# A change to a kernel

A Trainium2 kernel in raw Bass. Each change is traced through the code before it is run; then its result is given, and at the end why.

## The inputs

From the reference program:

~~~python
kernel_name = 'mk_conv_preact_d4_conv_nchw48_r2_64373b'
~~~

The reference program's inputs, by name, type and shape:

~~~text
x: float32 [4, 48, 128, 128]
L0_conv_qkv_w: float32 [144, 48, 1, 1]
L0_conv_dw_w: float32 [144, 1, 3, 3]
L0_conv_proj_w: float32 [48, 48, 1, 1]
L0_conv_temperature: float32 [1, 1, 1]
L1_conv_down_w: float32 [48, 48, 5]
L1_conv_down_b: float32 [48]
L1_conv_right_w: float32 [48, 48, 5]
L1_conv_right_b: float32 [48]
L1_conv_left_w: float32 [48, 48, 5]
L1_conv_left_b: float32 [48]
L2_conv_down_w: float32 [48, 48, 5]
L2_conv_down_b: float32 [48]
L2_conv_right_w: float32 [48, 48, 5]
L2_conv_right_b: float32 [48]
L2_conv_left_w: float32 [48, 48, 5]
L2_conv_left_b: float32 [48]
L3_conv_W1: float32 [48, 16]
L3_conv_b1: float32 [16]
L3_conv_gamma: float32 [8]
L3_conv_beta: float32 [8]
L3_conv_dw_w: float32 [8, 1, 3, 3]
L3_conv_dw_b: float32 [8]
L3_conv_pw_w: float32 [8, 8, 1, 1]
L3_conv_pw_b: float32 [8]
L3_conv_W2: float32 [8, 48]
L3_conv_b2: float32 [48]
~~~

## The kernel

This version passes the check below. Parts that the changes do not touch are left out, as marked.

~~~python
import itertools
from contextlib import ExitStack
import concourse.bass as bass
from concourse import mybir
ALU = mybir.AluOpType
ACT = mybir.ActivationFunctionType
AX = mybir.AxisListType.X
F32 = mybir.dt.float32
ds = bass.ds
NB, C, H, W = 4, 48, 128, 128
HALF = 64
P = HALF + C
LO, HI = slice(0, C), slice(HALF, P)
K2, J2 = H // 2, W // 2
SUB = K2 * J2
IMG = 2 * SUB
COLS = NB * IMG
BN = 512
# ... lines 19 to 21 left out
IN_ROWS = 16
IN_COLS = IN_ROWS * W
LOADS = H // IN_ROWS
BLK = 8
NBLK = K2 // BLK
ZSUB = (BLK + 2) * J2
PAIRS = 4 * NBLK
QK = 2 * C
# ... lines 30 to 34 left out
GAP = 6
HELD = 2 * (K2 // 8) - GAP
TOK = 48
# ... lines 38 to 43 left out
WQ = 16
NQ = W // WQ
LN_EPS = 1e-5
TWO = 2
FOUR = 4
# ... lines 49 to 58 stand in the diff
N_BAND = G * 3 * 5
# ... lines 60 to 64 left out
        self.eng, self.sem, self.links, self.turn = eng, sem, 0, None
# ... lines 66 to 70 left out
    def link(self, ins):
        ins.then_inc(self.sem, 1)
        self.links += 1
        self.eng.wait_ge(self.sem, self.links if self.turn is None else self.turn * self.rate + self.links)
def build(nc, x, qkv_t, v_w, dw_t, dw_v, proj_t, temp, scan_w, scan_b,
          w1, b1, gamma, beta, gdw, gdw_b, gpw_t, gpw_b, w2, b2,
          ident_c, group_half_c, group_flat_c, saved, flat, out):
    with ExitStack() as ctx:
        def sb(name, shape):
            return ctx.enter_context(nc.sbuf_tensor(name, shape, F32))
        def sem(name):
            return ctx.enter_context(nc.semaphore(name))
        image = sb("image", [128, COLS])
        identp = sb("identp", [128, 130])
        group_half = sb("group_half", [P, P])
# ... lines 86 to 91 left out
        gn_var = sb("gn_var", [128, NB])
        gn_std = sb("gn_std", [128, NB])
# ... lines 94 to 100 stand in the diff
        ident = identp[:, 1:129]
        one_row = ident[0:P, ONE:ONE + 1]
        image_l = image[0:P, :].rearrange("p (g s k j b) -> p g s k j b", g=2, s=2, k=K2, b=2)
        image_n = image[0:P, :].rearrange("p (g n b) -> p g b n", g=2, b=2)
        def cut(at, dims, parts=128):
            n = 1
            for m in dims:
                n *= m
            v = work[0:parts, at:at + n]
            if len(dims) == 2:
                v = v.rearrange("p (a b) -> p a b", a=dims[0])
# ... lines 112 to 138 stand in the diff
        v_sb, proj_sb, logits, probs, probs_n, mix_t = (cut(at + i * C, [C], C) for i in range(6))
        ones = cut(at + 6 * C, [C])
        at += 7 * C
        dwv_sb, temp_sb, col = cut(at, [9], C), cut(at + 9, [1], C), cut(at + 10, [8], QK)
# ... lines 143 to 155 stand in the diff
        back = kept + [cut(at - 256 - CHUNK, [CHUNK], P)]
        swap_tmp = cut(at - 256, [2, 64, 2], P)
# ... lines 158 to 161 left out
        at = 1024 + G * GW
# ... lines 163 to 169 left out
        at = WORK - KEPT * CHUNK
# ... lines 171 to 185 left out
        bank = [ctx.enter_context(nc.psum_tensor(f"bank{i}", [128, 512], F32)) for i in range(8)]
        bank_gram, bank_small, bank_wt = bank[2], bank[3], bank[4]
        bank_out = bank[5:7]
# ... lines 189 to 191 left out
        s_gate_w = sem("s_gate_w")
# ... lines 193 to 197 left out
        s_zero = sem("s_zero")
        s_border = sem("s_border")
        s_load = [sem(f"s_load{i}") for i in range(FOUR)]
        s_split = sem("s_split")
        s_stat = sem("s_stat")
# ... lines 203 to 206 left out
        s_gn = sem("s_gn")
# ... lines 208 to 213 stand in the diff
        s_square = sem("s_square")
        s_norm_sum = sem("s_norm_sum")
        s_sm_v = sem("s_sm_v")
        s_sm_a = sem("s_sm_a")
        s_sm_t = sem("s_sm_t")
        s_outw = sem("s_outw")
        s_conv = sem("s_conv")
        s_x1 = sem("s_x1")
        s_save = sem("s_save")
        s_raw = [sem(f"s_raw{i}") for i in range(SAVES)]
        s_keep = [sem(f"s_keep{g}") for g in range(2)]
        s_scan_w = sem("s_scan_w")
        s_scan_c = sem("s_scan_c")
# ... lines 227 to 264 left out
        def own_wait(eng, semaphore, value):
            if isinstance(value, int):
                eng.wait_ge(semaphore, value)
                return
            value = eng.compute_val(value)
            eng.wait_ge(s_gap, 2)
            eng.wait_ge(semaphore, value)
# ... lines 272 to 276 left out
        def piece(buf, t):
# ... lines 278 to 281 left out
            return buf.rearrange("p (s n) -> p s n", s=2)
        def summed(t):
# ... lines 284 to 290 stand in the diff
            if t == 0:
# ... lines 292 to 296 left out
        def send_rows(queue, t, parity):
            g, n = t // NBLK, t % NBLK
            for i in range(2):
                queue.dma_start(lines[parity, 2 * g + i, :, n * BLK:(n + 1) * BLK, :],
                                rows_home(t)[(LO, HI)[parity], i, :].rearrange("p (k w) -> p k w", k=BLK))\
                    .then_inc(s_flat[g][i] if n else s_first[g], 16)
# ... lines 303 to 322 stand in the diff
                           (b2_col[LO, :], b2.rearrange("(c o) -> c o", o=1)),
# ... lines 324 to 329 left out
            for c in range(G):
                gate_consts.append((pwr_sb[c * WQ:(c + 1) * WQ, :], gpw_t[c].partition_broadcast(WQ)))
                gate_consts.append((turned_norm[c * WQ:(c + 1) * WQ, 0:1], gamma[c:c + 1].partition_broadcast(WQ)))
# ... lines 333 to 368 stand in the diff
            def bring(t):
                g, n = t // NBLK, t % NBLK
                for half, rows in enumerate((LO, HI)):
                    src = saved[0][half].rearrange("c (g s n) -> c g s n", g=2, s=2)
# ... lines 373 to 439 left out
        def _(pool):
            pool_chain = Chain(pool, s_pool)
            def ms(v, value):
                pool_chain.link(nc.gpsimd.memset(v, value))
# ... lines 444 to 446 left out
            for m in range(2):
# ... lines 448 to 474 stand in the diff
                        continue
                    pool.wait_ge(s_norm_sum, TWO + n)
# ... lines 477 to 540 left out
            for b in range(1, NB):
                pool.wait_ge(s_tok[b], 16)
                pool.wait_ge(s_gn, 7 + b // 2)
                for j in range(3):
                    xn = toks[:, b, j * CHUNK:(j + 1) * CHUNK]
                    nc.gpsimd.tensor_scalar(xn, xn, gn_scale[:, b:b + 1], tok_shift[:, b, j:j + 1],
                                            ALU.mult, ALU.add).then_inc(s_xn, 1)
        @block.scalar
# ... lines 549 to 556 stand in the diff
                act.dma_start(dst, src).then_inc(s_const, 16)
            def split(c):
                m, b, k0 = c % FOUR, c // LOADS, c % LOADS * BLK
                act.wait_ge(s_load[m], 16 * (c // FOUR + 1))
                for q, lanes, dst in ((1, C, HI), (0, HALF, slice(0, HALF))):
                    at = m // 2 * HALF
                    src = in_bufs[m % 2][at:at + lanes, :].rearrange("p (k s j q) -> p s k j q", k=BLK, s=2, j=J2)
                    last = nc.scalar.copy(image_l[dst, b // 2, :, k0:k0 + BLK, :, b % 2], src[:, :, :, :, q])
                last.then_inc(s_split, 1)
            for c in range(LOADS):
                split(c)
            def deviation(r, c0=0, c1=NB, parts=128):
# ... lines 569 to 593 stand in the diff
            def exponentials(b):
                act.wait_ge(s_sm_v, 5 * b + 3)
# ... lines 596 to 648 stand in the diff
                src = summed(t) if layer else piece(image, t).rearrange("p s (n b) -> p b s n", b=2)
                dst = piece(image, t).rearrange("p s (n b) -> p b s n", b=2)
                for i in range(2):
                    b = t // NBLK * 2 + i
# ... lines 653 to 663 stand in the diff
                    return v.rearrange("p g k j b -> p g (k j) b")
                own_wait(act, s_swap, n + 1)
                nc.scalar.copy(swap_tmp[HI], part(LO, 1)).then_inc(s_swap, 1)
                own_wait(act, s_swap, n + 2)
# ... lines 668 to 767 left out
        def _(pe):
            mm = nc.tensor.matmul
            def group_sums(r, parts, groups, c0=0, c1=NB, which=(0, 1)):
                for i in which:
                    pe.wait_ge(s_gn_v, 3 * r + 1 + i)
                    mm(bank_gn[0:parts, i * NB + c0:i * NB + c1], groups, (mean_var[:, :, 0], gn_sq[:, :])[i][0:parts, c0:c1],
                       start=True, stop=True).then_inc(s_gn_mm, 1)
# ... lines 775 to 801 stand in the diff
                def gram_pair(i):
                    pe.wait_ge(s_qk_sb, pairs + (i + 1 + TWO))
                    if i == 0:
                        gram_free()
                    for c in range(2):
                        v = qk_sb[i % 2][:, c * 2 * QK:(c + 1) * 2 * QK]
                        last = mm(bank_gram[0:QK, 0:QK], v[:, 0:QK], v[:, QK:2 * QK], start=(i == 0 and c == 0),
                                  stop=(i == PAIRS - 1 and c == 1))
                    last.then_inc(s_gram, 1)
                for i in range(PAIRS + 1):
                    if i < PAIRS:
                        conv_pair(i)
                    if i:
                        gram_pair(i - 1)
                    if i in slots:
                        slots[i]()
            def norm_sums(b):
                pe.wait_ge(s_sm_v, 5 * b + 1)
                pe.wait_ge(s_norm_sum, TWO + (b + 1) * PAIRS)
                sums = norm_sum[b % 2].rearrange("p (c t s k) -> p c t s k", c=2, t=2, s=2)
                for n, (c, s) in enumerate(itertools.product(range(2), range(2))):
                    mm(bank_small[0:C, 0:C], ones, sums[:, c, 1, s, :], start=(n == 0), stop=(n == 3))
                for n, (c, s) in enumerate(itertools.product(range(2), range(2))):
                    mm(bank_small[0:C, C:C + 1], sums[:, c, 0, s, :], ones[:, 0:1], start=(n == 0), stop=(n == 3))
                for s in range(2):
                    last = mm(bank_small[0:C, 128:128 + C], ident[0:QK, s * C:(s + 1) * C],
# ... lines 828 to 880 stand in the diff
                wt = scan_wt[:, 3 * layer + kind]
                if scan == 0 and at and at % 16 == 0:
                    pe.wait_ge(s_ready, layer * (NBLK - 1) + at // 16)
                for g in range(2):
                    pe.wait_ge(s_state[g], done + (layer * (PASSES * STEPS + 1) + 1))
                    src = line(g, along_w, at)
# ... lines 887 to 1000 left out
        def _(dve):
# ... lines 1002 to 1052 left out
            v.memset(gn_var[:, :], 1.0).then_inc(s_stat, 1)
            dve.wait_ge(s_const, 16 * N_CONST)
            link(v.tensor_scalar(live_row[:, :], one_row, -1.0, 1.0, ALU.mult, ALU.add))
# ... lines 1056 to 1069 stand in the diff
                for s in range(2):
                    at = s * SUB + c % LOADS * BN
                    b = c // LOADS
                    last = take_stats(P, b, c % LOADS * 2 + s, image_n[:, b // 2, b % 2, at:at + BN])
                last.then_inc(s_stat, 1)
            for c in range(LOADS):
                x_stats(c)
# ... lines 1077 to 1084 stand in the diff
                dve.wait_ge(s_gram, pairs + (i + 1))
                v.tensor_copy(qk_sb[i % 2], bank[i % 2][:, 0:4 * QK]).then_inc(s_qk_sb, 1)
                dve.wait_ge(s_norm_sum, pairs + (i + 1))
                dve.wait_ge(s_qk_sb, pairs + (i + 1 + TWO))
                v.tensor_tensor(square[i % 2], qk_sb[i % 2], qk_sb[i % 2], ALU.mult).then_inc(s_square, 1)
            def softmax_step(b, t):
# ... lines 1091 to 1105 left out
                elif t == 3:
                    dve.wait_ge(s_sm_a, 2 * b + 2)
                    link(v.reciprocal(col[0:C, 7:8], col[0:C, 6:7]))
                    v.tensor_scalar(probs_n, probs, col[0:C, 7:8], None, ALU.mult).then_inc(s_sm_v, 1)
                elif t == 4:
                    dve.wait_ge(s_sm_t, 3 * b + 2)
                    v.tensor_copy(mix_t, bank_small[0:C, 64:64 + C]).then_inc(s_sm_v, 1)
# ... lines 1113 to 1132 stand in the diff
                    dve.wait_ge(s_conv, b * 2 * NBLK + 2 * n + (2 * NBLK + sub + 1))
                    if staged is not None:
                        dve.wait_ge(s_stage, staged)
                    dst = image_n[:, b // 2, b % 2, ds(sub * SUB + n * BN, BN)]
                    v.tensor_tensor(dst, dst, bank_out[sub][0:P, :], ALU.add).then_inc(s_x1, 1)
                    dve.wait_ge(s_x1, b * 2 * NBLK + 2 * n + (sub + 1 + TWO))
                    last = take_stats(P, b, 2 * n + sub, dst)
# ... lines 1140 to 1175 stand in the diff
                    softmax_step(NB - 1, t)
                if n >= NBLK - 3:
# ... lines 1178 to 1185 stand in the diff
                _, at = step_at(forward, n)
                src = (at - 1) % H if ahead else at
# ... lines 1188 to 1358 left out
    half = np.concatenate([np.arange(C) // 3, np.full(HALF - C, -1), np.arange(C) // 3])
# ... lines 1360 to 1384 left out
    saved = [nc.dram_tensor(f"saved{i}", (2, C, COLS), F32).ap() for i in range(2)]
    flat = nc.dram_tensor("flat_rows", (NB, C * H * W), F32).ap()
    out = nc.dram_tensor("out_0", (NB, C, H, W), F32, kind="ExternalOutput").ap()
    build(nc, saved=saved, flat=flat, out=out, **aps)
    r = run(nc, [{f"in_{k}": t for k, t in arrays.items()}], core_ids=[0])
    return r.results[0]["out_0"]
~~~

## The check

Each version is built for the chip and then run in the instruction-level simulator with its race detector on. The run must end, and the outputs must be finite and agree with the reference within bounds. A version can fail by a data race, a semaphore race, a deadlock, NaN or inf, wrong values, a read of memory that it has not written, or a refusal by the build. The simulator fills memory that was never written with NaN and refuses most reads of bytes that still belong to an earlier tile. The race detector takes semaphore waits and drains, with what follows from them, as order. Queue order serves between TensorE's matmuls and transposes, except in the row-tile case below; on another engine it does not order a compute instruction's write after an earlier compute instruction's read, whatever the distance. It also counts as data races, when nothing orders them, two engines on one PSUM bank and 32-partition quadrant, reads included; two matmuls from different row tiles of one tiling mode into one bank and quadrant; and two Pool instructions in which different Q7 cores both read or both write the same 16 partitions, the cores being counted from each operand's start partition. A wait on an engine's compute instruction covers its earlier compute instructions. Most reads of SBUF or PSUM bytes last written under another tensor's name are refused, padding included.

## Change 1, to the kernel above

~~~diff
--- before.py
+++ after.py
@@ -49,10 +49,13 @@
 ONE = C
 X_STATS = 1 + NB * LOADS
 SLOTS = (0, 2, 5, 8, 11, 14)
-N_CONST = 10
+N_CONST = 15
+BLOCKS = 2 * NB * NBLK
+Z_BUFS = 3
+TAIL = 2 * C // 3
 SAVES = 4
 KEPT = 5
-WORK = 13904
+WORK = 13952
 SLICE = 6
 N_GATE = 7 + 4 * G
 N_SCAN_DMA = 6 * 2 + 6 * 10
@@ -94,7 +97,8 @@
         gn_scale = sb("gn_scale", [128, NB])
         gn_shift = sb("gn_shift", [128, NB])
         live_row = sb("live_row", [P, 1])
-        scan_wt = sb("scan_wt", [P, 6, 3, P])
+        scan_area = sb("scan_area", [128, IN_COLS])
+        scan_wt = scan_area[0:P, 0:18 * P].rearrange("p (t m c) -> p t m c", t=6, m=3)
         band = sb("band", [128, 3 * G, 128])
         gates = sb("gates", [128, 8 * G + 9 * G])
         work = sb("work", [128, WORK])
@@ -112,27 +116,33 @@
             elif len(dims) == 3:
                 v = v.rearrange("p (a b c) -> p a b c", a=dims[0], b=dims[1])
             return v
-        in_bufs = [band[:, :, :].rearrange("p a b -> p (a b)")[:, 0:IN_COLS], cut(WORK - IN_COLS, [IN_COLS])]
-        rows_in = [b[0:P, :] for b in in_bufs]
-        blk_z = [cut(i * 2 * ZSUB, [2 * ZSUB], P) for i in range(2)]
-        blk_n = [cut((2 + i) * 2 * ZSUB, [2 * ZSUB], P) for i in range(2)]
-        blk_2 = [r.rearrange("p (e s n) -> p e s n", e=2, s=2) for r in rows_in]
-        at = 8 * ZSUB
-        qkv_sb = cut(at, [3 * C], P)
+        in_bufs = [band[:, :, :].rearrange("p a b -> p (a b)")[:, 0:IN_COLS], scan_area[:, :]]
+        blk_z = [cut(i * 2 * ZSUB, [2 * ZSUB]) for i in range(Z_BUFS)]
+        at = Z_BUFS * 2 * ZSUB
+        blk_2 = [cut(at + i * 4 * BN, [4 * BN], 96).rearrange("p (e s n) -> p e s n", e=2, s=2) for i in range(2)]
+        at += 8 * BN
+        qkv_sb = cut(at, [3 * C])
         at += 3 * C
-        qk_w = [cut(at + i * 6 * QK, [3, 2 * QK], P) for i in range(2)]
-        qk_w_taps = [w.rearrange("p d (t s c) -> p d t s c", t=2, s=2) for w in qk_w]
-        at += 12 * QK
-        qk_w2 = cut(at, [2, QK], P)
+        qkv_2 = cut(at, [QK], 96)
+        at += QK
+        qk_w = cut(at, [3, 2 * QK])
+        qk_w_taps = qk_w.rearrange("p d (t s c) -> p d t s c", t=2, s=2)
+        at += 6 * QK
+        qk_w2 = cut(at, [2, QK], 96)
         at += 2 * QK
-        v_taps = cut(at, [9, P], C)
-        at += 9 * P
-        out_w = [cut(at + i * 3 * P, [3, P], P) for i in range(2)]
-        at += 6 * P
-        out_w2 = cut(at, [2, C], P)
+        v_taps = cut(at, [9, 128], C)
+        at += 9 * 128
+        v_taps2 = cut(at, [2, 96], C)
+        at += 2 * 96
+        out_w = cut(at, [3, QK])
+        out_w_sides = out_w.rearrange("p d (s c) -> p d s c", s=2)
+        at += 3 * QK
+        out_w2 = cut(at, [2, C], 96)
         at += 2 * C
-        dw_sb = cut(at, [9, 3 * C], P)
-        at += 27 * C
+        dw_sb = cut(at, [9, 3 * C])
+        qk_sb = [cut(at + i * 4 * QK, [4 * QK]) for i in range(2)]
+        square = [cut(at + (2 + i) * 4 * QK, [4 * QK]) for i in range(2)]
+        at += 16 * QK
         gram = cut(at, [QK], QK)
         norms_sq, norms_sb = cut(at + QK, [C + 1], C), cut(at + QK + C + 1, [C + 1], C)
         at += 2 * QK + 2
@@ -143,13 +153,9 @@
         at += 18
         zero_row = cut(at, [J2], P)
         at += J2
-        qk_sb = [cut(at + i * 4 * C * 2, [4 * C * 2]) for i in range(2)]
-        at += 16 * C
-        square = [cut(at + i * 4 * QK, [4 * QK]) for i in range(2)]
-        at += 8 * QK
         band_tail = band[:, :, :].rearrange("p a b -> p (a b)")[:, IN_COLS:]
         norm_sum = [band_tail[:, i * 4 * QK:(i + 1) * 4 * QK] for i in range(2)]
-        assert at <= WORK - IN_COLS, at
+        assert at <= WORK, at
         nat = cut(0, [CHUNK], P)
         at = WORK - KEPT * CHUNK
         kept = [cut(at + i * CHUNK, [CHUNK], P) for i in range(KEPT)]
@@ -208,6 +214,8 @@
         s_wts = sem("s_wts")
         s_stage = sem("s_stage")
         s_pack = sem("s_pack")
+        s_pack_a = sem("s_pack_a")
+        s_fill = [sem(f"s_fill{i}") for i in range(Z_BUFS)]
         s_qk = sem("s_qk")
         s_qk_sb = sem("s_qk_sb")
         s_gram = sem("s_gram")
@@ -284,7 +292,7 @@
             return piece(image if t < HELD else back[t % GAP], t).rearrange("p s (n b) -> p b s n", b=2)
         def unsaved(eng, layer, t):
             if layer == 0:
-                eng.wait_ge(*((s_save, 32) if t < NBLK else (s_raw[t % NBLK // 2], 32)))
+                eng.wait_ge(*((s_save, 16 * 2 * 8) if t < NBLK else (s_raw[t % NBLK // 2], 32)))
             elif t < HELD:
                 eng.wait_ge(s_keep[t // NBLK], 32 * (NBLK, HELD - NBLK)[t // NBLK])
         def rows_home(t):
@@ -303,20 +311,55 @@
         def hidden_views(i):
             return (hid[:, i * 512:(i + 1) * 512].rearrange("p (g t c) -> p t g c", g=4, t=4),
                     bank[2 + i][:, :].rearrange("p (t g c) -> p t g c", t=4, g=4))
-        TAPS = [(LO, 0, 0, 1), (LO, 1, 0, 0), (HI, 0, 0, 2), (HI, 1, 0, 1), (LO, 1, 1, 2), (HI, 0, 1, 0)]
+        def conv_block(b, n):
+            return n if b == 0 else NBLK + (b - 1) * 2 * NBLK + n
+        def out_block(b, n):
+            return 2 * NBLK + b * 2 * NBLK + n if b < NB - 1 else BLOCKS - NBLK + n
+        def block_used(eng, g):
+            phase, n = divmod(g - NBLK, NBLK)
+            if phase % 2 and phase > 0 or phase == 2 * NB - 2:
+                eng.wait_ge(s_conv, 2 * NBLK + phase // 2 * 2 * NBLK + 2 * (n + 1))
+            else:
+                eng.wait_ge(s_qk, 4 + (phase // 2 + 1 if phase >= 0 else 0) * PAIRS + 4 * (n + 1))
+        GAPS = [(slice(C, HALF), slice(HALF + TAIL, P), 1, 0), (slice(P, 128), slice(TAIL, C), 0, 1)]
+        def quarter(m, dy, side):
+            part = (slice(HALF, HALF + TAIL), slice(0, TAIL))[side]
+            if dy == 1:
+                rows = blk_z[m][part, :].rearrange("p (s n) -> p s n", s=2)[:, :, J2:(BLK + 1) * J2]
+            else:
+                at = (dy // 2 + 1) * J2
+                rows = blk_z[m][part, at:at + 2 * (ZSUB - J2)].rearrange("p (s n) -> p s n", s=2)[:, ::-1, 0:BLK * J2]
+            cols = (slice(0, J2 - 1), slice(1, J2))[side]
+            return rows.rearrange("p s (k j) -> p s k j", j=J2)[:, :, :, cols]
+        def packed(m, dy, side):
+            rows = blk_2[m][dy * TAIL:(dy + 1) * TAIL, side].rearrange("p s (k j) -> p s k j", j=J2)
+            return rows[:, :, :, (slice(1, J2), slice(0, J2 - 1))[side]]
+        TAPS = [(slice(TAIL, HALF), 0, 0), (LO, 0, 1), (LO, 1, 0), (slice(HALF + TAIL, 128), 1, 2), (HI, 0, 2), (HI, 1, 1)]
         def conv_rows(sub):
             return [(0, 1, -1), (1, 0, 0), (2, 1, 0)] if sub == 0 else [(0, 0, 0), (1, 1, 0), (2, 0, 1)]
         @block.sync
         def _(sp):
             rows = x.rearrange("b c h w -> b c (h w)")
             sp.wait_ge(s_gap, 2)
-            with sp.Fori(0, NB) as b:
-                with sp.Fori(0, LOADS // FOUR) as q:
-                    for m in range(FOUR):
-                        sp.wait_ge(s_split, b * LOADS + q * FOUR + m + 1)
-                        src = rows[ds(b, 1), :, ds(q * FOUR * IN_COLS + m * IN_COLS, IN_COLS)]
-                        sp.dma_start(in_bufs[m % 2][(LO, HI)[m // 2], :],
-                                     src.rearrange("b c n -> (b c) n")).then_inc(s_load[m], 16)
+            def load(c):
+                m, b, k = c % FOUR, c // LOADS, c % LOADS
+                sp.wait_ge(s_split, c + 1)
+                sp.dma_start(in_bufs[m % 2][m // 2 * HALF:m // 2 * HALF + C, :],
+                             rows[b, :, k * IN_COLS:(k + 1) * IN_COLS]).then_inc(s_load[m], 16)
+            def fill(g):
+                m = g % Z_BUFS
+                sp.wait_ge(s_stage, g + 1)
+                for gap, channels, to, of in GAPS:
+                    dst, src = (blk_z[m][r, J2:J2 + 2 * (BLK + 1) * J2].rearrange("p (k j) -> p k j", j=J2)
+                                for r in (gap, channels))
+                    sp.dma_start(dst[:, :, to:to + J2 - 1], src[:, :, of:of + J2 - 1]).then_inc(s_fill[m], 16)
+            for c in range(3 * FOUR):
+                load(c)
+            for g in range(NBLK):
+                fill(g)
+                if 1 <= g < 6:
+                    for c in range(FOUR * (g + 2), FOUR * (g + 3)):
+                        load(c)
             gate_consts = [(gdw_sb, gdw.partition_broadcast(128)), (gam_sb, gamma.partition_broadcast(128)),
                            (bet_sb, beta.partition_broadcast(128)), (dwb_sb, gdw_b.partition_broadcast(128)),
                            (pwb_sb, gpw_b.partition_broadcast(128)),
@@ -333,36 +376,45 @@
                 gate_consts.append((turned_norm[c * WQ:(c + 1) * WQ, 1:2], beta[c:c + 1].partition_broadcast(WQ)))
                 gate_consts.append((w2r_sb[c * WQ:(c + 1) * WQ, :], w2[c].partition_broadcast(WQ)))
             assert len(gate_consts) == N_GATE
-            for dst, src in gate_consts:
-                sp.dma_start(dst, src).then_inc(s_gate_w, 16)
+            for g in range(NBLK, 2 * NBLK):
+                fill(g)
+                for dst, src in gate_consts[(g - NBLK) * 5:(g - NBLK + 1) * 5]:
+                    sp.dma_start(dst, src).then_inc(s_gate_w, 16)
             sp.wait_ge(s_b2_spread, 16 * 8)
             sp.dma_start(b2_tok[:, :], spread.rearrange("(p j) -> p j", j=3)).then_inc(s_b2_tok, 16)
-            sp.wait_ge(s_scan_w, 1)
-            n_dma = 0
-            for t in range(6):
+            def scan_weights(t):
                 for cols in (LO, HI):
                     sp.dma_start(scan_wt[ONE:ONE + 1, t, 1, cols], scan_b[:, t:t + 1].rearrange("c o -> o c"),
                                  allow_slow_non_contiguous=True).then_inc(s_scan_c, 16)
-                    n_dma += 1
-            for t in range(6):
-                for qi, rows in enumerate((LO, HI)):
+                for qi, part in enumerate((LO, HI)):
                     for qo, cols in enumerate((LO, HI)):
-                        shifts = [m for m in (-1, 0, 1) if 0 <= 2 * m + qi - qo + 2 < 5]
-                        for m in shifts:
-                            sp.dma_start(scan_wt[rows, t, m + 1, cols],
-                                         scan_w[t][:, 2 * m + qi - qo + 2, :]).then_inc(s_scan_c, 16)
-                            n_dma += 1
-            assert n_dma == N_SCAN_DMA
-            sp.wait_ge(s_x1, TWO + 2 * 2 * NBLK)
-            for half, rows in enumerate((LO, HI)):
-                sp.dma_start(saved[0][half, :, 0:2 * IMG], image[rows, 0:2 * IMG]).then_inc(s_save, 16)
-            for i in range(SAVES):
-                sp.wait_ge(s_x1, TWO + (NB - 1) * 2 * NBLK + (i + 1) * 2 * NBLK // SAVES)
-                for half, rows in enumerate((LO, HI)):
-                    dst, src = (v.rearrange("p (s n) -> p s n", s=2)[:, :, i * IMG // SAVES:(i + 1) * IMG // SAVES]
-                                for v in (saved[0][half, :, 2 * IMG:], image[rows, 2 * IMG:]))
-                    sp.dma_start(dst, src).then_inc(s_raw[i], 16)
-            sp.wait_ge(s_save, 32)
+                        for m in (-1, 0, 1):
+                            if 0 <= 2 * m + qi - qo + 2 < 5:
+                                sp.dma_start(scan_wt[part, t, m + 1, cols],
+                                             scan_w[t][:, 2 * m + qi - qo + 2, :]).then_inc(s_scan_c, 16)
+            for g in range(2 * NBLK, 4 * NBLK):
+                fill(g)
+                if 3 * NBLK <= g < 3 * NBLK + 6:
+                    if g == 3 * NBLK:
+                        sp.wait_ge(s_scan_w, 1)
+                    scan_weights(g - 3 * NBLK)
+            halves_in = [image[part, :].rearrange("p (g s n) -> p g s n", g=2, s=2) for part in (LO, HI)]
+            halves_out = [saved[0][half].rearrange("c (g s n) -> c g s n", g=2, s=2) for half in range(2)]
+            def keep(g, cols, signal):
+                for half in range(2):
+                    sp.dma_start(halves_out[half][:, g, :, cols], halves_in[half][:, g, :, cols]).then_inc(signal, 16)
+            for g in range(4 * NBLK, 7 * NBLK):
+                fill(g)
+                if g >= 5 * NBLK and g % 2:
+                    sp.wait_ge(s_x1, TWO + 2 * 2 * NBLK)
+                    i = (g - 5 * NBLK) // 2
+                    keep(0, slice(i * IMG // 8, (i + 1) * IMG // 8), s_save)
+            for g in range(7 * NBLK, BLOCKS):
+                fill(g)
+                for i in {4: (0,), 6: (1,), 7: (2, 3)}.get(g - 7 * NBLK, ()):
+                    sp.wait_ge(s_x1, TWO + (NB - 1) * 2 * NBLK + (i + 1) * 2 * NBLK // SAVES)
+                    keep(1, slice(i * IMG // SAVES, (i + 1) * IMG // SAVES), s_raw[i])
+            sp.wait_ge(s_save, 16 * 2 * 8)
             for i in range(SAVES):
                 sp.wait_ge(s_raw[i], 32)
             sp.wait_ge(s_back_gap, GAP)
@@ -448,27 +500,24 @@
                 nc.gpsimd.memset(in_bufs[m][32:HALF, :], 0.0)
                 nc.gpsimd.memset(in_bufs[m][96:128, :], 0.0).then_inc(s_gap, 1)
             pool.wait_ge(s_gap, 2)
+            ms(qk_w, 0.0)
+            ms(ones, 1.0)
+            nc.gpsimd.memset(out_w, 0.0).then_inc(s_zero, 1)
+            pool.wait_ge(s_zero, 1)
+            ms(zero_row, 0.0)
+            for m in range(Z_BUFS):
+                nc.gpsimd.memset(blk_z[m], 0.0).then_inc(s_border, 1)
             for m in range(2):
-                ms(blk_n[m], 0.0)
-                nc.gpsimd.memset(blk_z[m], 0.0).then_inc(s_border, 1)
-                pool.wait_ge(s_border, m + 1)
-            ms(ones, 1.0)
-            ms(zero_row, 0.0)
-            ms(qk_w[0], 0.0)
-            ms(qk_w[1], 0.0)
-            ms(qk_w2, 0.0)
-            ms(v_taps, 0.0)
-            ms(out_w[0], 0.0)
-            ms(out_w2, 0.0)
-            nc.gpsimd.memset(out_w[1], 0.0).then_inc(s_zero, 1)
-            pool.wait_ge(s_zero, 1)
-            nc.gpsimd.memset(scan_wt[:, :, :, :], 0.0).then_inc(s_scan_w, 1)
-            pool.wait_ge(s_scan_w, 1)
+                nc.gpsimd.memset(blk_2[m], 0.0).then_inc(s_border, 1)
+            pool.wait_ge(s_border, Z_BUFS + 2)
             for b in range(NB):
                 for i in range(PAIRS):
                     n = b * PAIRS + i
                     pool.wait_ge(s_square, n + 1)
                     if i == 0:
+                        if b == 1:
+                            pool.wait_ge(s_split, FOUR + NB * LOADS)
+                            nc.gpsimd.memset(scan_wt, 0.0).then_inc(s_scan_w, 1)
                         if b >= 2:
                             pool.wait_ge(s_sm_t, 3 * (b - 2) + 1)
                         nc.gpsimd.tensor_copy(norm_sum[b % 2], square[i % 2]).then_inc(s_norm_sum, 1)
@@ -549,8 +598,11 @@
         def _(act):
             consts = [(identp[:, :], ident_c), (group_half[:, :], group_half_c),
                       (qkv_sb[LO, :], qkv_t), (qkv_sb[HI, :], qkv_t),
-                      (dw_sb[LO].rearrange("p a b -> p (a b)"), dw_t.partition_broadcast(C)),
-                      (dw_sb[HI].rearrange("p a b -> p (a b)"), dw_t.partition_broadcast(C)),
+                      (qkv_sb[C:HALF, :], qkv_t[TAIL:C, :]), (qkv_sb[P:128, :], qkv_t[TAIL:C, :]),
+                      (qkv_2[0:TAIL, :], qkv_t[0:TAIL, 0:QK]), (qkv_2[TAIL:2 * TAIL, :], qkv_t[0:TAIL, 0:QK]),
+                      (qkv_2[2 * TAIL:3 * TAIL, :], qkv_t[0:TAIL, 0:QK]),
+                      (dw_sb[0:HALF].rearrange("p a b -> p (a b)"), dw_t.partition_broadcast(HALF)),
+                      (dw_sb[HALF:128].rearrange("p a b -> p (a b)"), dw_t.partition_broadcast(HALF)),
                       (v_sb, v_w), (dwv_sb, dw_v), (proj_sb, proj_t), (temp_sb, temp.partition_broadcast(C))]
             assert len(consts) == N_CONST
             for dst, src in consts:
@@ -569,25 +621,28 @@
                 act.wait_ge(s_gn_v, 3 * r + 3)
                 nc.scalar.activation(gn_std[0:parts, c0:c1], gn_var[0:parts, c0:c1], ACT.Sqrt).then_inc(s_gn_std, 1)
             deviation(0, 0, 1)
-            def stage(b, n, m):
+            def stage(g):
+                phase, n = divmod(g - NBLK, NBLK)
+                b = phase // 2 + (phase % 2 == 0) if phase < 2 * NB - 2 else NB - 1
+                b, m = max(b, 0), g % Z_BUFS
                 for sub in range(2):
                     kk0, rows = 1 - sub, BLK + 1
-                    top = isinstance(n, int) and n == 0 and sub == 1
-                    bottom = isinstance(n, int) and n == NBLK - 1 and sub == 0
+                    top, bottom = n == 0 and sub == 1, n == NBLK - 1 and sub == 0
                     if top or bottom:
                         o = sub * ZSUB + (0 if top else BLK + 1) * J2
-                        nc.scalar.copy(blk_z[m][:, o:o + J2], zero_row)
-                        nc.scalar.copy(blk_n[m][:, o:o + J2], zero_row)
+                        nc.scalar.copy(blk_z[m][0:P, o:o + J2], zero_row)
                         rows = BLK
                         kk0 += top
-                    for buf, part, d, e in ((blk_z, slice(0, P), (0, J2), (0, J2)),
-                                            (blk_n, LO, (0, J2 - 1), (1, J2)), (blk_n, HI, (1, J2), (0, J2 - 1))):
-                        dst = buf[m][part, sub * ZSUB + kk0 * J2:sub * ZSUB + (kk0 + rows) * J2]
-                        src = image_l[part, b // 2, sub, ds(n * BLK - 1 + kk0, rows), e[0]:e[1], b % 2]
-                        last = nc.scalar.activation(dst.rearrange("p (k j) -> p k j", j=J2)[:, :, d[0]:d[1]],
-                                                    src, ACT.Identity,
-                                                    bias=gn_shift[part, b:b + 1], scale=gn_scale[part, b:b + 1])
+                    dst = blk_z[m][0:P, sub * ZSUB + kk0 * J2:sub * ZSUB + (kk0 + rows) * J2]
+                    src = image_l[0:P, b // 2, sub, n * BLK - 1 + kk0:n * BLK - 1 + kk0 + rows, :, b % 2]
+                    last = nc.scalar.activation(dst.rearrange("p (k j) -> p k j", j=J2), src, ACT.Identity,
+                                                bias=gn_shift[0:P, b:b + 1], scale=gn_scale[0:P, b:b + 1])
                 last.then_inc(s_stage, 1)
+            def middle_row(g):
+                act.wait_ge(s_stage, g + 1)
+                for side in range(2):
+                    last = nc.scalar.copy(packed(g % 2, 1, side), quarter(g % Z_BUFS, 1, side))
+                last.then_inc(s_pack_a, 1)
             def norms(b):
                 act.wait_ge(s_sm_v, 5 * b + 2)
                 nc.scalar.activation(norms_sb, norms_sq, ACT.Sqrt).then_inc(s_sm_a, 1)
@@ -596,53 +651,34 @@
                 nc.scalar.activation(probs, logits, ACT.Exp, bias=col[0:C, 5:6],
                                      accum_out=col[0:C, 6:7]).then_inc(s_sm_a, 1)
             act.wait_ge(s_gn, 1)
-            act.wait_ge(s_border, 2)
-            for n in range(NBLK):
-                if n >= 2:
-                    act.wait_ge(s_qk, 4 * n)
-                stage(0, n, n % 2)
-                for c in range(4 * n, min(4 * n + 4, (NB - 1) * LOADS)):
-                    split(LOADS + c)
-            deviation(1, 1, NB)
-            act.wait_ge(s_gn, 2)
-            def attention(b, last=False):
-                for n in range(2):
-                    own_wait(act, s_conv, b * 2 * NBLK + (2 * NBLK - 2 + 2 * n))
-                    own_wait(act, s_qk, b * PAIRS + (PAIRS + 4 * n))
-                    stage(b + 1, n, n)
-                norms(b)
-                own_wait(act, s_qk, b * PAIRS + (PAIRS + 8))
-                stage(b + 1, 2, 0)
-                exponentials(b)
-                own_wait(act, s_qk, b * PAIRS + (PAIRS + 12))
-                stage(b + 1, 3, 1)
-                with act.Fori(2, NBLK // 2 - 1) as h:
-                    for u in range(2):
-                        own_wait(act, s_qk, b * PAIRS + 8 * h + (PAIRS + 4 * u))
-                        stage(b + 1, 2 * h + u, u)
-                for n in range(NBLK - 2, NBLK):
-                    own_wait(act, s_qk, b * PAIRS + (PAIRS + 4 * n))
-                    stage(b + 1, n, n % 2)
-                for n in range(2):
-                    own_wait(act, s_qk, b * PAIRS + (2 * PAIRS + 4 * n))
-                    stage(b, n, n)
-                if last:
-                    for n in range(2, NBLK):
-                        own_wait(act, s_conv, b * 2 * NBLK + (2 * NBLK + 2 * n - 2))
-                        stage(b, n, n % 2)
-                        if n in (3, 5):
-                            (norms if n == 3 else exponentials)(b + 1)
-                    return
-                with act.Fori(1, NBLK // 2 - 1) as h:
-                    for u in range(2):
-                        own_wait(act, s_conv, b * 2 * NBLK + 4 * h + (2 * NBLK + 2 * u - 2))
-                        stage(b, 2 * h + u, u)
-                for n in range(NBLK - 2, NBLK):
-                    own_wait(act, s_conv, b * 2 * NBLK + (2 * NBLK + 2 * n - 2))
-                    stage(b, n, n % 2)
-            for b in range(NB - 2):
-                attention(b)
-            attention(NB - 2, True)
+            act.wait_ge(s_border, Z_BUFS + 2)
+            stage(0)
+            middle_row(0)
+            stage(1)
+            middle_row(1)
+            for c in range(LOADS, LOADS + 4):
+                split(c)
+            stage(2)
+            for c in range(LOADS + 4, LOADS + 8):
+                split(c)
+            for g in range(2, BLOCKS):
+                block_used(act, g - 2)
+                middle_row(g)
+                if g == NBLK - 1:
+                    deviation(1, 1, NB)
+                    act.wait_ge(s_gn, 2)
+                if g + 1 < BLOCKS:
+                    stage(g + 1)
+                if g < 6:
+                    for c in range(LOADS + 4 * g, LOADS + 4 * g + 4):
+                        split(c)
+                phase, n = divmod(g - NBLK, NBLK)
+                if phase in (0, 2, 4) and n in (1, 2):
+                    (norms if n == 1 else exponentials)(phase // 2)
+                if phase == 5 and n in (3, 5):
+                    (norms if n == 3 else exponentials)(NB - 1)
+                if g == BLOCKS - 1:
+                    deviation(2, 0, 2)
             def normalise(layer, t):
                 act.wait_ge(s_gn, 2 * layer + 3 + t // NBLK)
                 unsaved(act, layer, t)
@@ -653,11 +689,6 @@
                     last = nc.scalar.activation(dst[:, i], src[:, i], ACT.Identity, bias=gn_shift[0:P, b:b + 1],
                                                 scale=gn_scale[0:P, b:b + 1])
                 return last
-            for n in range(NBLK):
-                act.wait_ge(s_conv, NB * 2 * NBLK + 2 * n - 2)
-                stage(NB - 1, n, n % 2)
-                if n == 0:
-                    deviation(2, 0, 2)
             def exchange(along_w, i, n):
                 def part(rows, s):
                     v = image_l[rows, :, s, :, ds(i, 1), :] if along_w else image_l[rows, :, s, ds(i, 1), :, :]
@@ -775,27 +806,25 @@
             pe.wait_ge(s_const, 16 * N_CONST)
             group_sums(0, P, group_half[:, :], 0, 1)
             pe.wait_ge(s_wts, 1)
-            def query_keys(stages, pairs, slots, gram_free, packed):
+            def query_keys(b, slots, gram_free):
+                pairs = b * PAIRS
                 def conv_pair(i):
                     n, sub, kp = i // 4, (i // 2) % 2, 2 * (i % 2)
+                    g = conv_block(b, n)
                     if i % 4 == 0:
-                        pe.wait_ge(s_stage, stages + (n + 1))
-                        if packed is not None:
-                            pe.wait_ge(s_pack, packed + (2 * n + 2))
+                        pe.wait_ge(s_fill[g % Z_BUFS], 32 * (g // Z_BUFS + 1))
+                        pe.wait_ge(s_pack_a, g + 1)
+                        pe.wait_ge(s_pack, 2 * g + 2)
                     pe.wait_ge(s_qk_sb, pairs + (i + 1))
                     for c in range(2):
                         dst = bank[i % 2][:, c * 2 * QK:(c + 1) * 2 * QK]
-                        prods = [(buf, dy, s, dk) for buf in range(2) for dy, s, dk in conv_rows(sub)
-                                 if packed is None or buf == 0 or dy == 2]
-                        for t, (buf, dy, s, dk) in enumerate(prods):
+                        for dy, s, dk in conv_rows(sub):
                             o = s * ZSUB + (1 + 2 * (kp + c) + dk) * J2
-                            last = mm(dst, (blk_z, blk_n)[buf][n % 2][:, o:o + 2 * J2],
-                                      qk_w[buf][:, dy],
-                                      start=(t == 0), stop=(packed is None and t == len(prods) - 1))
-                        for side in range(0 if packed is None else 2):
+                            mm(dst, blk_z[g % Z_BUFS][:, o:o + 2 * J2], qk_w[:, dy], start=(dy == 0), stop=False)
+                        for side in range(2):
                             o = (kp + c) * 2 * J2
                             last = mm(dst.rearrange("p (t s c) -> p t s c", t=2, s=2)[:, :, side, :],
-                                      blk_2[n % 2][:, side, sub, o:o + 2 * J2],
+                                      blk_2[g % 2][:, side, sub, o:o + 2 * J2],
                                       qk_w2[:, side, :].rearrange("p (t c) -> p t c", t=2),
                                       start=False, stop=(side == 1))
                     last.then_inc(s_qk, 1)
@@ -828,53 +857,53 @@
                               gram[:, s * C:(s + 1) * C], start=(s == 0), stop=(s == 1))
                 last.then_inc(s_sm_t, 1)
             def mixing(b):
-                own_wait(pe, s_sm_v, 5 * b + 4)
+                pe.wait_ge(s_sm_v, 5 * b + 4)
                 mm(bank_small[0:C, 64:64 + C], probs_n, proj_sb, start=True, stop=True).then_inc(s_sm_t, 1)
             def tap_weights(b):
                 if not isinstance(b, int) or b == 0:
                     pe.wait_ge(s_wts, 2)
                 pe.wait_ge(s_sm_v, 5 * b + 5)
                 for t in range(9):
-                    last = mm(bank_wt[0:P, t * C:(t + 1) * C], v_taps[:, t, :], mix_t, start=True, stop=True)
+                    mm(bank_wt[:, t * C:(t + 1) * C], v_taps[:, t, :], mix_t, start=True, stop=True)
+                for side in range(2):
+                    last = mm(bank_small[0:96, 256 + side * C:256 + (side + 1) * C], v_taps2[:, side, :], mix_t,
+                              start=True, stop=True)
                 last.then_inc(s_sm_t, 1)
-            def output_conv(b, stages, packed, behind={}):
+            def output_conv(b, behind={}):
                 pe.wait_ge(s_outw, b + 1)
                 for n in range(NBLK):
-                    pe.wait_ge(s_stage, stages + (n + 1))
-                    pe.wait_ge(s_pack, packed + (2 * n + 2))
+                    g = out_block(b, n)
+                    pe.wait_ge(s_fill[g % Z_BUFS], 32 * (g // Z_BUFS + 1))
+                    pe.wait_ge(s_pack_a, g + 1)
+                    pe.wait_ge(s_pack, 2 * g + 2)
                     for sub in range(2):
                         pe.wait_ge(s_x1, b * 2 * NBLK + (2 * n + sub + 1))
-                        prods = []
                         for dy, s, dk in conv_rows(sub):
                             o = s * ZSUB + (1 + dk) * J2
                             for side, cols in enumerate((LO, HI)):
-                                prods.append((cols, out_w[0][:, dy, cols], blk_z[n % 2][:, o:o + BLK * J2]))
+                                mm(bank_out[sub][cols, :], out_w_sides[:, dy, side, :],
+                                   blk_z[g % Z_BUFS][:, o:o + BLK * J2], start=(dy == 0), stop=False)
                         for side, cols in enumerate((LO, HI)):
-                            prods.append((cols, out_w2[:, side, :], blk_2[n % 2][:, side, sub, :]))
-                        for side, cols in enumerate((LO, HI)):
-                            prods.append((cols, out_w[1][:, 2, cols], blk_n[n % 2][:, o:o + BLK * J2]))
-                        for t, (cols, weights, data) in enumerate(prods):
-                            last = mm(bank_out[sub][cols, :], weights, data, start=(t < 2), stop=(t >= len(prods) - 2))
+                            last = mm(bank_out[sub][cols, :], out_w2[:, side, :], blk_2[g % 2][:, side, sub, :],
+                                      start=False, stop=True)
                         last.then_inc(s_conv, 1)
                         if (n, sub) in behind:
                             behind[n, sub]()
-            query_keys(0, 0, {PAIRS - 2: lambda: group_sums(1, P, group_half[:, :], 1, NB)}, lambda: None, None)
+            query_keys(0, {PAIRS - 2: lambda: group_sums(1, P, group_half[:, :], 1, NB)}, lambda: None)
             def next_query_keys(b):
-                query_keys(b * 2 * NBLK + NBLK, b * PAIRS + PAIRS,
-                           {SLOTS[1] - 1: lambda: norm_sums(b), SLOTS[4] - 1: lambda: mixing(b),
-                            SLOTS[5] - 1: lambda: tap_weights(b)},
-                           lambda: pe.wait_ge(s_sm_v, 5 * b + 1),
-                           b * 4 * NBLK)
+                query_keys(b + 1, {SLOTS[1] - 1: lambda: norm_sums(b), SLOTS[4] - 1: lambda: mixing(b),
+                                   SLOTS[5] - 1: lambda: tap_weights(b)},
+                           lambda: pe.wait_ge(s_sm_v, 5 * b + 1))
             for b in range(NB - 2):
                 next_query_keys(b)
-                output_conv(b, b * 2 * NBLK + 2 * NBLK, b * 4 * NBLK + 2 * NBLK)
+                output_conv(b)
             next_query_keys(NB - 2)
-            output_conv(NB - 2, (2 * NB - 2) * NBLK, (NB - 2) * 4 * NBLK + 2 * NBLK,
+            output_conv(NB - 2,
                         {(1, 0): lambda: norm_sums(NB - 1), (5, 0): lambda: mixing(NB - 1),
                          (6, 0): lambda: tap_weights(NB - 1),
                          (6, 1): lambda: group_sums(2, P, group_half[:, :], 0, 2, (0,)),
                          (7, 1): lambda: group_sums(2, P, group_half[:, :], 0, 2, (1,))})
-            output_conv(NB - 1, (2 * NB - 1) * NBLK, (NB - 1) * 4 * NBLK)
+            output_conv(NB - 1)
             def step(layer, done, scan, n):
                 forward, along_w, kind, _ = SCANS[scan]
                 at, _ = step_at(forward, n)
@@ -1056,14 +1085,16 @@
             v.tensor_copy(group_tok[:, :].rearrange("p (g n) -> p g n", n=8),
                           group_half[:, 0:C].rearrange("p (g n) -> p g n", n=3)[:, :, 0:1].to_broadcast([P, 16, 8]))
             dve.wait_ge(s_zero, 1)
-            for rows, pos, buf, dx in TAPS:
+            for part, side, dx in TAPS:
                 for dy in range(3):
-                    v.tensor_tensor(qk_w_taps[buf][rows, dy, :, pos, :],
-                                    qkv_sb[rows, 0:QK].rearrange("p (t c) -> p t c", t=2),
-                                    dw_sb[rows, dy * 3 + dx, 0:QK].rearrange("p (t c) -> p t c", t=2), ALU.mult)
-            for side, dx in ((0, 0), (1, 2)):
-                for dy, rows in enumerate((LO, HI)):
-                    last = v.tensor_tensor(qk_w2[rows, side, :], qkv_sb[rows, 0:QK], dw_sb[rows, dy * 3 + dx, 0:QK], ALU.mult)
+                    v.tensor_tensor(qk_w_taps[part, dy, :, side, :],
+                                    qkv_sb[part, 0:QK].rearrange("p (t c) -> p t c", t=2),
+                                    dw_sb[part, dy * 3 + dx, 0:QK].rearrange("p (t c) -> p t c", t=2), ALU.mult)
+            for side in range(2):
+                for dy in range(3):
+                    part = slice(dy * TAIL, (dy + 1) * TAIL)
+                    last = v.tensor_tensor(qk_w2[part, side, :], qkv_2[part, :], dw_sb[part, dy * 3 + 2 * side, 0:QK],
+                                           ALU.mult)
             last.then_inc(s_wts, 1)
             def x_stats(c):
                 dve.wait_ge(s_split, c + 1 + FOUR)
@@ -1077,8 +1108,14 @@
             dve.wait_ge(s_stat, 1 + LOADS)
             group_norm(0, P, NSTAT, 0, 1)
             for t in range(9):
-                for cols in (LO, HI):
-                    last = v.tensor_scalar(v_taps[:, t, cols], v_sb, dwv_sb[:, t:t + 1], None, ALU.mult)
+                for cols, channels in ((LO, LO), (slice(C, HALF), slice(TAIL, C)), (HI, LO),
+                                       (slice(P, 128), slice(TAIL, C))):
+                    v.tensor_scalar(v_taps[:, t, cols], v_sb[:, channels], dwv_sb[:, t:t + 1], None, ALU.mult)
+            for side in range(2):
+                for dy in range(3):
+                    t = dy * 3 + 2 * side
+                    last = v.tensor_scalar(v_taps2[:, side, dy * TAIL:(dy + 1) * TAIL], v_sb[:, 0:TAIL],
+                                           dwv_sb[:, t:t + 1], None, ALU.mult)
             last.then_inc(s_wts, 1)
             def take_pair(pairs, i):
                 dve.wait_ge(s_qk, pairs + (i + 1 + 4))
@@ -1113,20 +1150,15 @@
                 else:
                     dve.wait_ge(s_sm_t, 3 * b + 3)
                     taps = bank_wt[:, 0:9 * C].rearrange("p (y x c) -> p y x c", y=3, x=3)
-                    for rows, pos, buf, dx in TAPS:
-                        v.tensor_copy(out_w[buf][rows, :, (LO, HI)[pos]], taps[rows, :, dx, :])
-                    for side, dx in ((0, 0), (1, 2)):
-                        for dy, rows in enumerate((LO, HI)):
-                            last = v.tensor_copy(out_w2[rows, side, :], taps[rows, dy, dx, :])
-                    last.then_inc(s_outw, 1)
-            def pack(stages, n, sides=(0, 1)):
-                dve.wait_ge(s_stage, stages + (n + 1))
+                    for part, side, dx in TAPS:
+                        v.tensor_copy(out_w_sides[part, :, side, :], taps[part, :, dx, :])
+                    v.tensor_copy(out_w2, bank_small[0:96, 256:256 + 2 * C].rearrange("p (s c) -> p s c", s=2))\
+                        .then_inc(s_outw, 1)
+            def pack(g, sides=(0, 1)):
+                dve.wait_ge(s_stage, g + 1)
                 for side in sides:
-                    src = (HI, LO)[side]
-                    rows = blk_n[n % 2][src, :].rearrange("p (s n) -> p s n", s=2)
-                    v.tensor_copy(blk_2[n % 2][HI, side], rows[:, :, J2:(BLK + 1) * J2])
-                    v.tensor_copy(blk_2[n % 2][LO, side, 0], rows[:, 1, 0:BLK * J2])
-                    last = v.tensor_copy(blk_2[n % 2][LO, side, 1], rows[:, 0, J2:(BLK + 1) * J2])
+                    for dy in (0, 2):
+                        last = v.tensor_copy(packed(g % 2, dy, side), quarter(g % Z_BUFS, dy, side))
                     last.then_inc(s_pack, 1)
             def add_block(b, n, staged, between=None):
                 for sub in range(2):
@@ -1140,36 +1172,39 @@
                     if between and sub == 0:
                         between()
                 return last
+            pack(0)
             for i in range(PAIRS):
                 take_pair(0, i)
                 if 1 <= i <= (NB - 1) * LOADS:
                     x_stats(LOADS + i - 1)
+                if i % 4 in (1, 2) and i // 4 < NBLK - 1:
+                    pack(i // 4 + 1, (i % 4 - 1,))
                 if i == PAIRS - 3:
                     dve.wait_ge(s_stat, X_STATS)
                     group_norm(1, P, NSTAT, 1, NB)
-            pack(NBLK, 0)
+            pack(conv_block(1, 0))
             def take_all(b):
                 for i in range(PAIRS):
                     take_pair(b * PAIRS + PAIRS, i)
                     if i % 4 in (1, 2) and i // 4 < NBLK - 1:
-                        pack(b * 2 * NBLK + NBLK, i // 4 + 1, (i % 4 - 1,))
+                        pack(conv_block(b + 1, i // 4 + 1), (i % 4 - 1,))
                     if i == PAIRS - 3:
-                        pack(b * 2 * NBLK + 2 * NBLK, 0)
+                        pack(out_block(b, 0))
                     if i in SLOTS:
                         softmax_step(b, SLOTS.index(i))
             for b in range(NB - 2):
                 take_all(b)
                 for n in range(NBLK - 1):
-                    pack(b * 2 * NBLK + 2 * NBLK, n + 1)
-                    add_block(b, n, b * 2 * NBLK + n + (2 * NBLK + 2))
-                add_block(b, NBLK - 1, None, lambda: pack(b * 2 * NBLK + 3 * NBLK, 0)).then_inc(s_stat, 1)
+                    pack(out_block(b, n + 1))
+                    add_block(b, n, out_block(b, n + 1) + 1)
+                add_block(b, NBLK - 1, None, lambda: pack(conv_block(b + 2, 0))).then_inc(s_stat, 1)
             take_all(NB - 2)
             dve.wait_ge(s_stat, X_STATS + 2)
             for n in range(NBLK):
                 if n < NBLK - 1:
-                    pack((2 * NB - 2) * NBLK, n + 1)
-                last = add_block(NB - 2, n, (2 * NB - 2) * NBLK + n + 2 if n < NBLK - 1 else None,
-                                 (lambda: pack((2 * NB - 1) * NBLK, 0)) if n == NBLK - 1 else None)
+                    pack(out_block(NB - 2, n + 1))
+                last = add_block(NB - 2, n, out_block(NB - 2, n + 1) + 1 if n < NBLK - 1 else None,
+                                 (lambda: pack(out_block(NB - 1, 0))) if n == NBLK - 1 else None)
                 if n == NBLK - 1:
                     last.then_inc(s_stat, 1)
                 for t in {0: (0,), 1: (1,), 3: (2,), 4: (3,), 5: (4,), 7: (5,)}.get(n, ()):
@@ -1178,8 +1213,8 @@
                     group_norm(2, P, NSTAT, 0, 2, (n - NBLK + 3,))
             for n in range(NBLK):
                 if n < NBLK - 1:
-                    pack((2 * NB - 1) * NBLK, n + 1)
-                last = add_block(NB - 1, n, (2 * NB - 1) * NBLK + n + 2 if n < NBLK - 1 else None)
+                    pack(out_block(NB - 1, n + 1))
+                last = add_block(NB - 1, n, out_block(NB - 1, n + 1) + 1 if n < NBLK - 1 else None)
             last.then_inc(s_stat, 1)
             def step(layer, done, scan, n):
                 forward, along_w, kind, ahead = SCANS[scan]
~~~

### Trace

**1. Inventory.**
- Constants: `N_CONST` 15, `BLOCKS` = 64, `Z_BUFS` = 3, `TAIL` = 32, `WORK` +48 columns.
- `scan_area` [128, 2048] holds both the second input buffer and `scan_wt`.
- `work` cuts: three `blk_z` over 128 partitions, `blk_2` over 96, no `blk_n`; `qk_sb`/`square` lie over `dw_sb`.
- New semaphores `s_pack_a`, `s_fill[3]`; helpers for block numbers, gaps and quarters.
- SP: loads, gap fills, gate constants, scan weights and saves interleaved.
- Pool: fewer memsets, `scan_wt` cleared at b == 1.
- Activation: one loop over g; `deviation(2, 0, 2)` moves to its end.
- TensorE: fewer products, wider `bank_wt`, tap sums in `bank_small` columns 256 to 351.
- DVE: new `TAPS`, `pack(g)`, renumbered waits.

**2. Space and overlap.** Blocks take 3840 + 4096 columns, weights end near 10672, and adding 1536 and the small cuts gives about 12820, under 13952. `qk_sb` plus `square` is 1536 columns against 1296 of `dw_sb`. Does `take_pair` overwrite `dw_sb` too early? It waits for `s_qk`, and TensorE waited `s_wts` 1 first, so the reads are covered. `scan_wt` uses 2016 of 2048 columns; its memset waits for `s_split` 36, meaning all 32 splits after the four initial counts.

**3. Block numbering.** `conv_block`: image 0 is 0..7, image 1 is 8..15, image 2 is 24..31, image 3 is 40..47. `out_block`: 16..23, 32..39, 48..55, 56..63. In `stage`, phases -1..6 give b = 0,1,0,2,1,3,2,3, which agrees. `block_used(56)`: phase 6, n = 0, wait 16+48+2 = 66, right for an `s_conv` starting at 16. `block_used(10)`: phase 0, n = 2, wait 4+32+12 = 48, also right.

**4. Buffer reuse.** `stage(g + 1)` writes `blk_z[(g+1) % 3]`, last used by g-2, after `block_used(act, g - 2)`. TensorE had waited for fill, `s_pack_a` and `s_pack` of g-2, so the DMA, Activation and DVE accesses are all covered. DVE's `pack(g)` writes `blk_2[g % 2]`. Its `s_stage` wait implies only g-3; is g-2 covered? `pack(n+1)` follows `take_pair` 4n+1, whose `s_qk` wait proves block n-1 complete. In output phases it follows the adds of block n-1, which wait for `s_conv`.

**5. Fill and quarters.** Sub 0 writes columns 64..639 and sub 1 640..1215; `fill` covers exactly 64..1215 in 18 rows. Each fill adds 32, and the waits are 32*(g//3+1), with no later fill of that buffer in flight. For `quarter` dy = 0, the reversed pair gives sub 1 rows 0..7 and sub 0 rows 1..8; dy = 2 gives sub 1 rows 1..8 and sub 0 rows 2..9. Both match `conv_rows`. Column 0 of partitions 48..63 keeps what `stage` writes there, image times scale plus shift. The input padding is zero; the shift of those lanes is computed in omitted lines, so a value risk remains.

**6. Weights.** `(slice(TAIL, HALF), 0, 0)` writes 32..63 and `(LO, 0, 1)` then replaces 32..47, leaving 48..63 with dx = 0. The same scheme serves 96..127. Starts 32 and 96 with 32 lanes, and 64 with 32 or 48, are legal. These are write-after-write on one DVE queue, not a write after an earlier read. `bank_small` reaches column 352 of 512.

**7. SP order.** Loads 0..11, then 12..15 after fill 1, up to 28..31 after fill 5; Activation splits 16..19 in iteration 2. Load c needs split c-4, which is always earlier. At g = 60 the save waits for adds n ≤ 1 of image 3, whose fills 56, 57 and the staged block 58 are already done. At g = 62 it waits for blocks up to 59, and at 63 all fills have been issued. No cycle comes from SP. Gate constants: 39 fit eight groups of five.

**8. Softmax on Activation.** `norms(3)` sits at g = 51 after `stage(52)`; DVE step 2 at n = 3 needs it and holds nothing that g = 51 needs, since `block_used(49)` is met. `exponentials(3)` at g = 53 needs block 51 used and DVE's step at n = 3; DVE asks for it at n = 4. This resolves.

**9. `deviation(2, 0, 2)`.** The old code ran it in the final stage loop under `if n == 0`, right after block 56 was staged. The new line is `if g == BLOCKS - 1: deviation(2, 0, 2)`, at g = 63, after `block_used(act, 61)`. Who waits for its `s_gn_std`? DVE runs `group_norm(2, P, NSTAT, 0, 2, (n - NBLK + 3,))` at n = 5, 6, 7 of image 2: steps 0, 1, 2. TensorE's `group_sums` for r = 2 wait for `s_gn_v` 7 and 8, at (6,1) and (7,1). That leaves step 2 for the variance, `s_gn_v` 9, and for what follows the square root: scale, shift and `s_gn`. The body is in omitted lines, but the unsplit `group_norm(0, ...)` and `group_norm(1, ...)` must finish through `s_gn`, and printed code calls r = 2 with no fourth step.

**10. Following that wait.** DVE at n = 7 of image 2 has done `pack(56)` and its add, then step 2. It posts `s_gn_v` 9 and would wait for `s_gn_std`. Activation reaches g = 58 and calls `block_used(56)`, `s_conv` ≥ 66. TensorE's `output_conv(3)` block 56 can run with pack 56, and sub 0 and sub 1 need `s_x1` 49 and 50, both met by the finished image 2 adds. So Activation passes g = 58. At g = 59 it needs block 57. TensorE needs `s_pack` ≥ 116 for 57, and `pack(57)` belongs to DVE's image 3 loop, which has not begun. Activation stops at g = 59, short of 63, so `s_gn_std` never comes. DVE, TensorE and Activation wait in a ring.

**11. Weighing.** The ring holds on every schedule if step 2 consumes the square root, as the old placement strongly suggests. The only escape is a later unseen step. The remaining lesser risk is the column 0 value of step 5. The forecast is a hang near the start of image 3's output convolution.

Verdict before the run: it deadlocks (chance of passing: 33 in 100).

### Result

The version failed with a data race.

~~~text
RaceCondition: Single-core race (core 0)
WRITE(work) without proper synchronization with prior op WRITE(work) which is DVE instruction #8, but this WRITE is only synchronized with DVE instructions through #6.
Prior Instruction I-14422 : DVE TensorTensor wait:S[s_zero]>=1 out=[dt.float32@work_set+454640:[[13952, 32], [96, 2], [1, 48]]] in=[dt.float32@work_set+454400:[[13952, 32], [1, 96]], dt.float32@work_set+457136:[[13952, 32], [1, 96]]] op=AluOpType.mult 
Current Instruction I-14425 : DVE TensorTensor out=[dt.float32@work_set+8176:[[13952, 48], [96, 2], [1, 48]]] in=[dt.float32@work_set+7936:[[13952, 48], [1, 96]], dt.float32@work_set+10816:[[13952, 48], [1, 96]]] op=AluOpType.mult 
~~~

## Trying a fix

The message names the write by `(slice(TAIL, HALF), 0, 0)` (partitions 32 to 63, DVE #8, the last `dy`) and the write by `(LO, 0, 1)` (partitions 0 to 47), synchronized only through #6. Both write side 0 of `qk_w`; 32 to 47 overlap. Step 6 saw this but took queue order as enough. The new `TAPS` set it off; `(slice(HALF + TAIL, 128), 1, 2)` and `(HI, 1, 1)` overlap on 96 to 111, and the `out_w_sides` copies repeat both. A start at partition 48 is avoided by the wide writes, so they must stay and finish first. Putting both first lets one counted wait per pass serve all overlaps, in both places. Separately, `deviation(2, 0, 2)` at g = 63 likely closes the ring of steps 9 and 10; it returns behind `stage(56)`.

~~~diff
--- before.py
+++ after.py
@@ -216,4 +216,5 @@
         s_pack = sem("s_pack")
         s_pack_a = sem("s_pack_a")
+        s_taps = sem("s_taps")
         s_fill = [sem(f"s_fill{i}") for i in range(Z_BUFS)]
         s_qk = sem("s_qk")
@@ -335,5 +336,5 @@
             rows = blk_2[m][dy * TAIL:(dy + 1) * TAIL, side].rearrange("p s (k j) -> p s k j", j=J2)
             return rows[:, :, :, (slice(1, J2), slice(0, J2 - 1))[side]]
-        TAPS = [(slice(TAIL, HALF), 0, 0), (LO, 0, 1), (LO, 1, 0), (slice(HALF + TAIL, 128), 1, 2), (HI, 0, 2), (HI, 1, 1)]
+        TAPS = [(slice(TAIL, HALF), 0, 0), (slice(HALF + TAIL, 128), 1, 2), (LO, 0, 1), (LO, 1, 0), (HI, 0, 2), (HI, 1, 1)]
         def conv_rows(sub):
             return [(0, 1, -1), (1, 0, 0), (2, 1, 0)] if sub == 0 else [(0, 0, 0), (1, 1, 0), (2, 0, 1)]
@@ -678,5 +679,5 @@
                 if phase == 5 and n in (3, 5):
                     (norms if n == 3 else exponentials)(NB - 1)
-                if g == BLOCKS - 1:
+                if g == BLOCKS - NBLK - 1:
                     deviation(2, 0, 2)
             def normalise(layer, t):
@@ -1086,9 +1087,13 @@
                           group_half[:, 0:C].rearrange("p (g n) -> p g n", n=3)[:, :, 0:1].to_broadcast([P, 16, 8]))
             dve.wait_ge(s_zero, 1)
-            for part, side, dx in TAPS:
+            for n, (part, side, dx) in enumerate(TAPS):
+                if n == 2:
+                    dve.wait_ge(s_taps, 1)
                 for dy in range(3):
-                    v.tensor_tensor(qk_w_taps[part, dy, :, side, :],
-                                    qkv_sb[part, 0:QK].rearrange("p (t c) -> p t c", t=2),
-                                    dw_sb[part, dy * 3 + dx, 0:QK].rearrange("p (t c) -> p t c", t=2), ALU.mult)
+                    last = v.tensor_tensor(qk_w_taps[part, dy, :, side, :],
+                                           qkv_sb[part, 0:QK].rearrange("p (t c) -> p t c", t=2),
+                                           dw_sb[part, dy * 3 + dx, 0:QK].rearrange("p (t c) -> p t c", t=2), ALU.mult)
+                if n == 1:
+                    last.then_inc(s_taps, 1)
             for side in range(2):
                 for dy in range(3):
@@ -1151,6 +1156,10 @@
                     dve.wait_ge(s_sm_t, 3 * b + 3)
                     taps = bank_wt[:, 0:9 * C].rearrange("p (y x c) -> p y x c", y=3, x=3)
-                    for part, side, dx in TAPS:
-                        v.tensor_copy(out_w_sides[part, :, side, :], taps[part, :, dx, :])
+                    for n, (part, side, dx) in enumerate(TAPS):
+                        if n == 2:
+                            dve.wait_ge(s_taps, b + 2)
+                        last = v.tensor_copy(out_w_sides[part, :, side, :], taps[part, :, dx, :])
+                        if n == 1:
+                            last.then_inc(s_taps, 1)
                     v.tensor_copy(out_w2, bank_small[0:96, 256:256 + 2 * C].rearrange("p (s c) -> p s c", s=2))\
                         .then_inc(s_outw, 1)
~~~

The wait on the second wide write covers the first too, so both overlaps are ordered. `s_taps` reads 1 after the weights and b + 2 in each image's step, with no other user. At g = 55 block 56 is already staged, so DVE can finish image 2 and post `s_gn_v` 9 without Activation. Space is unchanged. Left-out lines, the gap lanes' shift and later scan areas could still hide a fault. Chance of passing: 66 in 100.

The patched version passed the check.

The run confirms that the counted waits satisfy the check; the patched version was not run on a chip. The patch orders the overlapping writes at both uses of `TAPS`; the message reports only the pair in `qk_w`, and the race in `out_w_sides` is inferred from the same overlaps. "DVE #8, the last `dy`" is false: the message's columns and operands give `dy` 0. The `deviation(2, 0, 2)` hunk rests on left-out `group_norm` lines and was not tested alone.

## Why change 1 failed

The deciding rule is the check's: semaphore waits and drains, with what follows from them, give order, and queue order is said to serve between TensorE's matmuls and transposes, except in the row-tile case. The message shows that it did not order these two DVE writes, which stand three instructions apart. The later value must stay in the shared lanes, so the order matters. Before the change the `TAPS` targets were disjoint, so these writes needed no order among themselves.

On a chip, the VectorE page's model holds an instruction whose output starts in another quadrant than the previous output until earlier Vector instructions finish. I-14425 starts in quadrant 0 after outputs in quadrant 1, and the HI and `out_w_sides` cases also change quadrant. By that model only the checker objects; the page says no vendor document describes it, and no chip run is shown.

The trace in hindsight. Step 6 found the double write of lanes 32 to 47 and dismissed it: "These are write-after-write on one DVE queue, not a write after an earlier read." It took the check's explicit mention of write after read as permission for write after write. It also never asked about the copies into `out_w_sides`.

Steps 9 and 10 describe a different, later fault. The numbers recount: at g = 59 `block_used(57)` needs `s_conv` 68, and TensorE needs `s_pack` 116 from `pack(57)`. The ring is likely but not run, since the race ended the first run. The patched version cannot show it: there `deviation(2, 0, 2)` runs at g = 55, right after `stage(56)`, as in the starting kernel. Step 11 forecast the hang and named no race at all, although the one among the setup instructions comes far earlier.

To carry over. When a change makes one instruction overwrite part of an earlier one's output on the same engine, intersect partitions and columns of the two writes. Outside TensorE, look for a completion wait or a drain that orders them, directly or through other waits; do not count on queue order, which this checker did not accept here on DVE.
